# A change to a kernel

A Trainium2 kernel in raw Bass. Each change is traced through the code before it is run; then its result is given, and at the end why.

## The inputs

The reference program's inputs, by name, type and shape:

~~~text
x: float32 [4, 512, 512]
ctx_1024: float32 [4, 512, 256]
L0_attn_w_q: float32 [512, 512]
L0_attn_w_k: float32 [512, 512]
L0_attn_w_v: float32 [512, 512]
L0_attn_w_o: float32 [512, 512]
L0_xattn_in_proj_w: float32 [512, 256]
L0_xattn_conv_w: float32 [512, 4]
L0_xattn_conv_b: float32 [512]
L0_xattn_x_proj_w: float32 [48, 512]
L0_xattn_dt_proj_w: float32 [512, 16]
L0_xattn_dt_proj_b: float32 [512]
L0_xattn_A_log: float32 [512, 16]
L0_xattn_D: float32 [512]
L0_ffn_router_w: float32 [8, 512]
L0_ffn_w_gate: float32 [8, 352, 512]
L0_ffn_w_up: float32 [8, 352, 512]
L0_ffn_w_down: float32 [8, 512, 352]
~~~

## The kernel

This version passes the check below. Parts that the changes do not touch are left out, as marked.

~~~python
from contextlib import ExitStack
import concourse.bass as bass
from concourse import mybir
P = 128
NB, S, E = 4, 512, 512
KT = E // P
TOK = NB * S
TT = TOK // P
TB = S // P
HD, HG = 32, 4
NG = 4
NST = 16
# ... lines 13 to 15 left out
DR = 16
NBC = 2 * NST
XR = 3 * NBC + DR
TURNS = NB * NG
NE, FI = 8, 352
FK = 3
# ... lines 22 to 26 left out
KB = 1024
# ... lines 28 to 37 left out
F16 = mybir.dt.float16
MAX_STEP = [[m for m in range(16) if 1 + m // 3 == n] for n in range(NST)]
# ... lines 40 to 51 stand in the diff
    def turn(self, i, per):
        self.at, self.n, self.per = i * per + self.done, 0, per
    def ended(self, turns):
        assert self.n == self.per, (self.n, self.per)
        self.done, self.n, self.per = self.done + turns * self.per, 0, None
        self.at = self.done
    def mark(self, ins):
        ins.then_inc(self.sem, 1)
        self.n += 1
        if self.per is None:
            self.done, self.at, self.n = self.done + 1, self.done + 1, 0
        return self.at + self.n
    def link(self, ins):
        self.eng.wait_ge(self.sem, self.mark(ins))
def apart(eng, steps):
    eng.sem_inc(steps, 1)
def decoder_layer(nc, x, ctx_t, w_attn_t, in_w_t, ssm_par, xp_t, dt_w_t, router_t, wg_t, wu_t, wd_t,
                  k_square, k_sel, k_shift, k_head, k_route, out):
    x_tok = x.rearrange("b (t p) c -> b p t c", p=P)
    with ExitStack() as ctx:
        base = (nc.sbuf_base + 63) // 64 * 64
        def at(name, offset, shape, dt):
            return nc.alloc_sbuf_tensor_at(name, shape, dt, offset=base + int(offset))
        def psum(name, shape, dt):
            return ctx.enter_context(nc.psum_tensor(name, shape, dt))
        def sem(name):
            return ctx.enter_context(nc.semaphore(name))
        o = 0
        def take(name, shape, dt, size):
            nonlocal o
            t = at(name, o, shape, dt)
            o += size
# ... lines 84 to 92 stand in the diff
        q16 = take("q16", [P, S], BF16, KB)
        k16 = take("k16", [P, S], BF16, KB)
        vf = take("vf", [P, TB, HG, HD + 1], F32, 2112)
        pT = take("pT", [P, NPT, S], F32, NPT * 2 * KB)
        sp_ab = take("sp_ab", [P, S], F32, 2 * KB)
        sp_ex = take("sp_ex", [P, S], F32, 2 * KB)
        sp_u1 = take("sp_u1", [P, S], F32, 2 * KB)
        sp_one = take("sp_one", [P, 1], F32, 32)
        dt_wc = take("dt_wc", [XR, P], F32, 512)
        mT = take("mT", [P, S], BF16, KB)
        xqT = take("xqT", [P, KT, TOK], BF16, 16 * KB)
        scale_row = take("scale_row", [P, TOK], F32, 8 * KB)
        assert o <= 86 * KB, o
        f_junk = at("f_junk", 0, [P, KT, E], F32)
        f_xc = at("f_xc", 8 * KB, [P, TB, E], F32)
        f_xm = at("f_xm", 16 * KB, [P, TB, E], F32)
        f_xq = at("f_xq", 24 * KB, [P, TB, E], BF16)
        f_dg = at("f_dg", 28 * KB, [P, TB, P], F32)
# ... lines 111 to 125 stand in the diff
        j_x = at("j_x", 128 * KB, [P, TB, E], F32)
        wT = at("wT", 136 * KB, [P, 4, KT, E], BF16)
        j_q = at("j_q", 136 * KB, [P, TB, E], BF16)
        j_qT = at("j_qT", 140 * KB, [P, KT, S], BF16)
        j_m = at("j_m", 144 * KB, [P, 2, E], F32)
# ... lines 131 to 136 left out
        maskK = take("maskK", [P, P], BF16, 256)
        triB = take("triB", [P, P], BF16, 256)
# ... lines 139 to 145 stand in the diff
        wstat = take("wstat", [P, 3, 4], F32, 64)
        cqk = take("cqk", [P, 2], F32, 64)
# ... lines 148 to 168 left out
        assert o <= 198 * KB + 256, o / KB
        xd = at("xd", 199 * KB, [XR, TOK], F32)
# ... lines 171 to 177 stand in the diff
        wd = at("wd", 88 * KB, [P, NE, FK, E], F32)
        e_x = at("e_x", 136 * KB, [P, 2, E], F32)
# ... lines 180 to 212 left out
        assert o <= 146 * KB, o / KB
        iota_e = c_route[:, 0:TT * NE].rearrange("p (t e) -> p t e", e=NE)
# ... lines 215 to 224 stand in the diff
        d_x = [sem(f"d_x{i}") for i in range(NB)]
        d_zero, d_route = sem("d_zero"), sem("d_route")
        consts, zeroed = sem("consts"), sem("zeroed")
        wabs_done, wsum_done, wt_done = sem("wabs_done"), sem("wsum_done"), sem("wt_done")
        dve_steps, act_steps, pool_steps = sem("dve_steps"), sem("act_steps"), sem("pool_steps")
# ... lines 230 to 247 stand in the diff
        d_jx, j_used, j_quant, j_tr, j_trev, j_proj, j_x1, j_stats, j_rstd, j_silu, j_zt, j_gate = map(
            sem, ("d_jx", "j_used", "j_quant", "j_tr", "j_trev", "j_proj", "j_x1", "j_stats", "j_rstd",
                  "j_silu", "j_zt", "j_gate"))
        j_stats2, j_rstd2, j_nm2, j_norm, j_nt, j_ntev, j_lg, j_lgev = map(
            sem, ("j_stats2", "j_rstd2", "j_nm2", "j_norm", "j_nt", "j_ntev", "j_lg", "j_lgev"))
# ... lines 253 to 257 left out
        d_ey = [sem("d_ey0"), sem("d_ey1")]
        hi_done, w_split, e_hi = sem("hi_done"), sem("w_split"), sem("e_hi")
        e_tr, e_trev, e_g, e_silu, e_act, e_at, e_atev, e_d, e_dev = map(
            sem, ("e_tr", "e_trev", "e_g", "e_silu", "e_act", "e_at", "e_atev", "e_d", "e_dev"))
        vf_ones = sem("vf_ones")
# ... lines 263 to 268 stand in the diff
            def load_w(w):
                sp.dma_start(w_stage[:, w], w_attn_t[w].rearrange("(k p) o -> p k o", p=P)).then_inc(d_w[w], 16)
            def load_x(b):
                sp.dma_start(xa[:, b * TB:(b + 1) * TB], x_tok[b]).then_inc(d_x[b], 16)
            def load_ctx(b):
                sp.dma_start(f_ctx[:, b], ctx_t[b].rearrange("(k p) l -> p k l", p=P)).then_inc(d_ctx[b > 0], 16)
# ... lines 275 to 281 stand in the diff
            sp.dma_start(in_w[:], in_w_t.rearrange("(k p) o -> p k o", p=P)).then_inc(d_ssm, 16)
            load_ctx(0)
            sp.dma_start(dt_w[:], dt_w_t).then_inc(d_ssm, 16)
            sp.dma_start(xp_w[:], xp_t.rearrange("(g p) c -> p g c", p=P)).then_inc(d_ssm, 16)
            sp.dma_start(rw[:], router_t.rearrange("(k p) e -> p k e", p=P)).then_inc(d_const, 16)
            for w in range(1, 4):
                load_w(w)
            for b in range(1, NB):
                load_x(b)
                load_ctx(b)
# ... lines 292 to 297 stand in the diff
                    sp.dma_start(wd[:, e, 0:FK - 1], wd_t[e, 0:(FK - 1) * P].rearrange("(f p) o -> p f o", p=P)).then_inc(d_wd, 16)
                    sp.dma_start(wd[0:FL, e, FK - 1], wd_t[e, (FK - 1) * P:FI]).then_inc(d_wd, 16)
            for b in range(NB):
                sp.wait_ge(j_used, b + 1)
                sp.dma_start(j_x[:], x_tok[b]).then_inc(d_jx, 16)
# ... lines 303 to 323 left out
            for c in range(4):
                sp.wait_ge(d_out[c], 16 * (TT // 4))
        @block.gpsimd
        def _(pool):
            own = Chain(pool, pool_own)
            nc.gpsimd.memset(zeros[:], 0.0).then_inc(zeroed, 1)
# ... lines 330 to 351 stand in the diff
                    own.link(nc.gpsimd.tensor_tensor(sp_ab[:], sp_u1[:], sp_one[:, 0:1].broadcast_to([P, S]), ALU.subtract))
                elif part == 1:
                    own.link(nc.gpsimd.tensor_tensor(sp_ex[:], sp_ex[:], sp_ab[:], ALU.subtract))
                elif part == 2:
                    pool.wait_ge(dt_relu, i)
                    own.link(nc.gpsimd.tensor_tensor(sp_ab[:], sp_ex[:], du[:, par_], ALU.add))
                elif part == 3:
                    pool.wait_ge(dt_ln, i)
                    own.link(nc.gpsimd.tensor_tensor(delta[:, par_], delta[:, par_], sp_ab[:], ALU.add))
                    pool.sem_inc(dt_done, 1)
                else:
                    nc.gpsimd.tensor_tensor(du[:, par_], delta[:, par_], uy[:, nx], ALU.mult).then_inc(du_done, 1)
            pool.wait_ge(dt_u1, 1)
# ... lines 365 to 383 stand in the diff
                pool.wait_ge(j_stats, b + 1)
                nc.gpsimd.tensor_tensor(rstd[:], vare[:], halfs[:], ALU.pow).then_inc(j_rstd, 1)
            def rstd_2(b):
                pool.wait_ge(j_stats2, b + 1)
                nc.gpsimd.tensor_tensor(rs2[:, bass.ts(b, TB)], vare[:], halfs[:], ALU.pow).then_inc(j_rstd2, 1)
# ... lines 389 to 403 left out
            for t in range(TT):
                if t >= 4:
                    pool.wait_ge(o_done, t - 3)
                for j in range(2):
                    pool.indirect_dma_start(
                        out=o_r[:, t % 4, j], out_offset=None, in_=slots_y,
                        in_offset=bass.IndirectOffsetOnAxis(ap=slot[:, j, t:t + 1], axis=0)).then_inc(g_row[t % 4], 16)
# ... lines 411 to 417 stand in the diff
            def magnitudes(w):
                act.wait_ge(d_w[w], 16)
                own.link(nc.scalar.activation(f_junk[:], w_stage[:, w], ACT.Abs, accum_out=wstat[:, 0, w:w + 1]))
                act.sem_inc(wabs_done, 1)
            magnitudes(0)
            def take_in(b, g):
                act.wait_ge(f_in, b * NG + g + 1)
                nc.scalar.activation(f_xp[:, g, DC - 1:], bank[3 + g % 2][:], ACT.Copy).then_inc(f_inev, 1)
            def first_tap(b, g):
                act.wait_ge(f_inev, b * NG + g + 3)
# ... lines 428 to 447 stand in the diff
            def take_xd(b):
                act.wait_ge(f_xd, b + 1)
                nc.scalar.activation(xd[:, bass.ts(b, S)], bank[5][0:XR, :], ACT.Copy).then_inc(f_xdev, 1)
            def front(b, before):
# ... lines 452 to 461 left out
                if before is None:
# ... lines 463 to 477 stand in the diff
                                         bank[t % 2].bitcast(BF16)[:, 0:E].rearrange("p (k c) -> p k c", k=KT),
# ... lines 479 to 486 stand in the diff
                silu_u(b, 3)
            front(0, None)
            with act.Fori(0, NB - 1) as i:
# ... lines 490 to 505 left out
            act.wait_ge(f_silu, NB * NG + 2)
            nc.scalar.preload_act_table_set("natural_log_exp_and_others")
            own.link(nc.scalar.activation(negA[:], par[:, :, DC + 3:], ACT.Exp))
            own.link(nc.scalar.activation(negA[:], negA[:], ACT.Copy, scale=-1.0))
            for part in range(4):
# ... lines 511 to 537 stand in the diff
                        apart(act, act_steps)
                        nc.scalar.activation(q16[:], qf[:], ACT.Copy).then_inc(q16_done, 1)
                        act.wait_ge(k_ev, it + 1)
                        apart(act, act_steps)
                        nc.scalar.activation(k16[:], kf[:], ACT.Copy).then_inc(k16_done, 1)
                        act.wait_ge(v_ps, it + 1)
                        for t in range(TB):
                            ins = nc.scalar.activation(vf[:, t, :, 0:HD],
                                                       ps_v[:, t * P:(t + 1) * P].rearrange("p (h d) -> p h d", d=HD),
                                                       ACT.Identity, scale=dqv[:, bass.ds(b * TB + t, 1)])
                        ins.then_inc(v_ev, 1)
                    if n == 1:
                        nc.scalar.activation(dt_wc[:], dt_w[:, bass.ds((it + 1) % NG * P, P)], ACT.Copy).then_inc(dtw_ev, 1)
                    for hh in QZ_STEP.get(n, []):
                        nc.scalar.activation(qz[hh % 2][:], qf[:], ACT.Copy, scale=headm[:, hh:hh + 1]).then_inc(qz_done, 1)
# ... lines 553 to 558 stand in the diff
                        hh, kt = i // TB, i % TB
                        w = S - kt * P
# ... lines 561 to 567 stand in the diff
            act.sem_inc(main_done, 1)
# ... lines 569 to 573 left out
            def gate(b, t):
                nc.scalar.activation(j_z[:, t], xa[:, b * TB + t], ACT.Silu, bias=nmean[:, t:t + 1],
                                     scale=rstd[:, t:t + 1]).then_inc(j_silu, 1)
            def norm(b):
# ... lines 578 to 581 left out
                for t in range(TB):
                    act.wait_ge(j_nt, b * TB + t + 1)
                    nc.scalar.activation(j_n[:, t % 2], xa[:, b * TB + t], ACT.Identity,
                                         bias=nm2[:, bass.ds(b * TB + t, 1)],
                                         scale=rs2[:, bass.ds(b * TB + t, 1)]).then_inc(j_norm, 1)
# ... lines 587 to 656 left out
        def _(pe):
# ... lines 658 to 666 left out
            def project_in(b, g):
                pe.wait_ge(f_inev, b * NG + g + 1)
                for k in range(KC):
                    last = mm(bank[3 + g % 2][:], in_w[:, k, g * P:(g + 1) * P], f_ctx[:, b, k],
                              start=k == 0, stop=k == KC - 1)
                last.then_inc(f_in, 1)
            def project_xd(b):
                pe.wait_ge(f_silu, b * NG + NG + 2)
                pe.wait_ge(f_xdev, b + 1)
                for g in range(NG):
                    last = mm(bank[5][0:XR, :], xp_w[:, g], uy[:, b * NG + g], start=g == 0, stop=g == NG - 1)
                last.then_inc(f_xd, 1)
            def front(b, before):
# ... lines 680 to 685 left out
                for t in range(TB):
                    pe.wait_ge(f_quant, b * TB + t + 1)
                    pe.wait_ge(f_trev, b * TB + t + 1)
                    for k in range(KT):
                        last = nc.tensor.transpose(bank[t % 2].bitcast(BF16)[:, k * P:(k + 1) * P],
# ... lines 691 to 697 left out
            mm(bank[7][:, 0:3], onesF[:], wstat[:, 0, 1:], start=True, stop=True).then_inc(wsum_done, 1)
            pe.wait_ge(d_ctx[1], 16 * (NB - 1))
            with pe.Fori(0, NB - 1) as i:
                front(i + 1, i)
            pe.wait_ge(f_trev, TT + 2)
# ... lines 703 to 720 stand in the diff
                        last = mm(ps_y[:, t * P:(t + 1) * P], hC[:, n % NHC, t * P:(t + 1) * P], identF[:],
                                  start=n == 0 and t == 0, stop=n == NST - 1, is_transpose=True, skip_group_check=True)
                    last.then_inc(y_acc, 1)
# ... lines 724 to 755 left out
                def values(i):
                    hh, kt = i // TB, i % TB
                    pe.wait_ge(exp_done, it * 16 + i + 2)
                    if kt == 0 and hh >= 2:
                        pe.wait_ge(o_ev, it * HG + hh + 1)
                    for qt in range(kt, TB):
                        last = mm(ps_o[hh % 2][:, qt * (HD + 1):(qt + 1) * (HD + 1)], pT[:, i % NPT, (qt - kt) * P:(qt - kt + 1) * P],
# ... lines 763 to 775 stand in the diff
                            mm(ps_y[:, t * P:(t + 1) * P], Du[:, t * P:(t + 1) * P], identF[:], start=False, stop=False,
                               is_transpose=True, skip_group_check=True)
                    if n == 0:
# ... lines 779 to 781 left out
                        for k in range(KT):
                            last = mm(ps_misc[:], wT[:, 0, k, bass.ds(g * P, P)], xqT[:, k, bass.ds(b * S, S)],
# ... lines 784 to 786 left out
                        for k in range(KT):
                            last = mm(ps_k[:], wT[:, 1, k, bass.ds(g * P, P)], xqT[:, k, bass.ds(b * S, S)],
                                      start=k == 0, stop=k == KT - 1)
                        last.then_inc(k_ps, 1)
                        for t in range(TB):
                            for k in range(KT):
                                last = mm(ps_v[:, t * P:(t + 1) * P], xqT[:, k, bass.ds(b * S + t * P, P)],
# ... lines 794 to 797 left out
                    if n == MT_STEP:
                        pe.wait_ge(mhl_done, it + 1)
                        pe.wait_ge(dt_abs, it + 2)
                        for t in range(TB):
                            last = nc.tensor.transpose(ps_misc.bitcast(BF16)[0:2 * HG, t * P:(t + 1) * P],
# ... lines 803 to 808 left out
                    if n == 3:
                        pe.wait_ge(q_ev, it + 1)
# ... lines 811 to 820 stand in the diff
                    pe.wait_ge(j_quant, b * TB + t + 1)
                    pe.wait_ge(j_trev, b * TB + t + 1)
                    for k in range(KT):
                        last = nc.tensor.transpose(bank[t % 2].bitcast(BF16)[:, k * P:(k + 1) * P],
                                                   j_q[:, t, k * P:(k + 1) * P], identB[:])
                    last.then_inc(j_tr, 1)
            def project(b):
                for t in range(TB):
                    pe.wait_ge(j_trev, b * TB + t + 3)
                    pe.wait_ge(j_x1, b * TB + t + 1)
                    for k in range(KT):
                        last = mm(bank[2 + t % 2][:], j_qT[:, k, t * P:(t + 1) * P], wT[:, 3, k],
                                  start=k == 0, stop=k == KT - 1)
                    last.then_inc(j_proj, 1)
            def gate_t(b, tiles):
                for t in tiles:
                    pe.wait_ge(j_silu, b * TB + t + 1)
                    pe.wait_ge(j_gate, b * TB + (t - 1 if t == 3 else 1))
                    for k in range(KT):
                        last = nc.tensor.transpose(ps_z[t % 3][:, k * P:(k + 1) * P], j_z[:, t, k * P:(k + 1) * P],
                                                   identF[:])
                    last.then_inc(j_zt, 1)
            def route(b):
                def logits(t):
                    pe.wait_ge(j_ntev, b * TB + t + 3)
                    for k in range(KT):
                        last = mm(bank[7][:, t * NE:(t + 1) * NE], j_nT[:, t % 2, k * P:(k + 1) * P], rw[:, k],
# ... lines 848 to 894 left out
            def act_t(j, c):
                pe.wait_ge(e_act, j + 3)
                pe.wait_ge(e_atev, j + 1)
                for f in range(FK):
                    w = P if f < FK - 1 else FL
                    last = nc.tensor.transpose(bank[5][0:w, f * P:(f + 1) * P], e_a[:, c, f * P:f * P + w], identF[:])
                last.then_inc(e_at, 1)
            def down(j, c, e):
                pe.wait_ge(e_atev, j + 2)
                pe.wait_ge(e_dev, j + 1)
                for f in range(FK):
                    w = P if f < FK - 1 else FL
                    last = mm(bank[6 + c][:], e_aT[0:w, c, f], wd[0:w, e, f], start=f == 0, stop=f == FK - 1)
# ... lines 908 to 928 left out
        @block.vector
# ... lines 930 to 947 stand in the diff
                own.link(v.reciprocal(wstat[:, 2, r], wstat[:, 1, r]))
                for w in range(w_0, w_0 + ws):
                    own.link(v.tensor_scalar(w_stage[:, w], w_stage[:, w], wstat[:, 2, w:w + 1], 1.0, ALU.mult, ALU.min))
                    own.link(v.tensor_scalar(w_stage[:, w], w_stage[:, w], -1.0, ROUND, ALU.max, ALU.add))
# ... lines 952 to 962 left out
            def quantise_x(b):
# ... lines 964 to 974 left out
                for t in range(TB):
                    last = v.tensor_scalar(f_dg[:, t], identF[:], dq[:, bass.ds(b * TB + t, 1)], None, ALU.mult)
                last.then_inc(f_diag, 1)
            def convolve(b, g):
                dve.wait_ge(f_tap, b * NG + g + 1)
                for j in range(1, DC):
                    ins = v.scalar_tensor_tensor(out=f_cv[:, g % 2], in0=f_xp[:, g, j:j + S], scalar=par[:, g, j:j + 1],
                                                 in1=f_cv[:, g % 2], op0=ALU.mult, op1=ALU.add)
# ... lines 983 to 1000 stand in the diff
                convolve(b, 1)
# ... lines 1002 to 1013 left out
            for b in range(1, NB):
                dve.wait_ge(d_x[b], 16)
            with dve.Fori(0, NB - 1) as i:
                own.turn(i, FRONT_DVE)
# ... lines 1018 to 1048 stand in the diff
                    own.link(v.reciprocal(rden[:, hh], po[:, :, HD]))
# ... lines 1050 to 1064 stand in the diff
                                               in1=scale_row[:, bass.ts(b, S)], op0=ALU.mult, op1=ALU.mult).then_inc(q_ev, 1)
                        dve.wait_ge(k_ps, it + 1)
                        v.tensor_tensor(kf[:], ps_k[:], scale_row[:, bass.ts(b, S)], ALU.mult).then_inc(k_ev, 1)
# ... lines 1068 to 1071 left out
                    if n == 6:
                        dve.wait_ge(max_done, it * 16 + 16)
                        own.link(v.tensor_copy(mhl[:, :, 0:HG], mx[:]))
# ... lines 1075 to 1082 stand in the diff
            dve.sem_inc(main_done, 1)
            def stats(b, done):
                apart(dve, dve_steps)
# ... lines 1086 to 1281 left out
    a["k_sel"] = np.tile(np.eye(NBC, dtype=f), (3, 1))
# ... lines 1283 to 1299 left out
~~~

## The check

Each version is built for the chip and then run in the instruction-level simulator with its race detector on. The run must end, and the outputs must be finite and agree with the reference within bounds. A version can fail by a data race, a semaphore race, a deadlock, NaN or inf, wrong values, a read of memory that it has not written, or a refusal by the build. The simulator fills memory that was never written with NaN and refuses most reads of bytes that still belong to an earlier tile.

## Change 1, to the kernel above

~~~diff
--- before.py
+++ after.py
@@ -40,12 +40,14 @@
 AT_STEP = [[i for i in range(16) if 8 + i // 2 == n] for n in range(NST)]
 QZ_STEP = {3: [0], 4: [1], 10: [2], 12: [3]}
 HEAD_STEP = [11, 13, 14, NST]
-SUM_FIRST, SUM_LAST = 9, 14
-NSUM = SUM_LAST - SUM_FIRST + 1
-NACC = NST - NSUM
+DVE_DBU = [6, 7, 8, 9, 10, 11, 12, 13]
+POOL_DBU = [n for n in range(NST) if n not in DVE_DBU]
+NDV, NPL = len(DVE_DBU), len(POOL_DBU)
+LAG = 3
 DELTA_STEP = [7, 9, 10, 12, 13]
 MT_STEP = 7
-NDA, NBS, NH, NHC, NPT = 4, 4, 3, 4, 3
+NDA, NDB, NBB, NCC, NH, NHC, NPT = 2, 4, 4, 8, 4, 4, 3
+AHEAD = 3
 class Chain:
     def __init__(self, eng, sem):
         self.eng, self.sem, self.done, self.at, self.n, self.per = eng, sem, 0, 0, 0, None
@@ -84,9 +86,9 @@
             return t
         delta = take("delta", [P, 2, S], F32, 4 * KB)
         du = take("du", [P, 2, S], F32, 4 * KB)
-        dA = take("dA", [P, NDA, S], F32, NDA * 2 * KB)
-        dBu = take("dBu", [P, NDA, S], F32, NDA * 2 * KB)
-        Bs = take("Bs", [P, NBS, S], F32, NBS * 2 * KB)
+        dBu = take("dBu", [P, NDB, S], F32, NDB * 2 * KB)
+        Bs = [take(f"Bs{s}", [P, S], F32, 2 * KB) for s in range(AHEAD, NBB)]
+        Cs = [take(f"Cs{s}", [P, S], F32, 2 * KB) for s in range(AHEAD, NCC)]
         hC = take("hC", [P, NHC, S], F32, NHC * 2 * KB)
         qf = take("qf", [P, S], F32, 2 * KB)
         kf = take("kf", [P, S], F32, 2 * KB)
@@ -111,15 +113,13 @@
         f_ctx = at("f_ctx", 30 * KB, [P, NB, KC, S], F32)
         f_xp = at("f_xp", 46 * KB, [P, NG, S + DC - 1], F32)
         f_cv = at("f_cv", 55 * KB, [P, 2, S], F32)
-        f_r1 = at("f_r1", 134 * KB, [P, S], F32)
         uy = at("uy", 88 * KB, [P, TURNS, S], F32)
         w_stage = at("w_stage", 88 * KB, [P, 4, KT, E], F32)
-        bcs = at("bcs", 120 * KB, [3 * NBC, TOK], BF16)
-        dt_w = at("dt_w", 124 * KB, [XR, E], F32)
         in_w = at("in_w", 126 * KB, [P, KC, E], F32)
-        h = at("h", 126 * KB, [P, NH, S], F32)
+        h = at("h", 124 * KB, [P, NH, S], F32)
         xp_w = at("xp_w", 130 * KB, [P, NG, XR], F32)
-        Du = at("Du", 134 * KB, [P, S], F32)
+        dt_w = at("dt_w", 134 * KB, [XR, E], F32)
+        Du = sp_u1
         qz = [at("qz0", 86 * KB, [P, S], F32), at("qz1", 132 * KB, [P, S], F32)]
         zeros = at("zeros", 132 * KB, [P, E], F32)
         j_z = at("j_z", 120 * KB, [P, TB, E], F32)
@@ -139,7 +139,8 @@
         onesF = take("onesF", [P, P], F32, 512)
         onesB = take("onesB", [P, P], BF16, 256)
         headm = take("headm", [P, HG], F32, 32)
-        sel = take("sel", [3 * NBC, NBC, P], BF16, 8 * KB)
+        Cs = [take(f"Cs{s}", [P, S], F32, 2 * KB) for s in range(AHEAD)] + Cs
+        Bs = [take("Bs0", [P, S], F32, 2 * KB)] + [at(f"Bs{s}", (118 + 2 * s) * KB, [P, S], F32) for s in range(1, AHEAD)] + Bs
         shift = take("shift", [P, HG, P], BF16, KB)
         par = take("par", [P, NG, DC + 3 + NST], F32, 384)
         negA = take("negA", [P, NG, NST], F32, 256)
@@ -171,7 +172,6 @@
         j_n = at("j_n", 199 * KB, [P, 2, E], F32)
         j_nT = at("j_nT", 203 * KB, [P, 2, E], F32)
         c_sq = at("c_sq", 84 * KB, [P, 4, P], F32)
-        c_sel = at("c_sel", 86 * KB, [3 * NBC, NBC], F32)
         c_shift = at("c_shift", 199 * KB, [P, HG, P], F32)
         wg = at("wg", 0, [P, NE, KT, FI], F32)
         wu = at("wu", 44 * KB, [P, NE, KT, FI], F32)
@@ -215,10 +215,11 @@
         keep_c = c_route[:, TT * NE:2 * TT * NE].rearrange("p (e t) -> p e t", t=TT)
         tile_no = c_route[:, 2 * TT * NE:].rearrange("p (j e) -> p j e", e=NE)
         bank = [psum(f"bank{i}", [P, 512], F32) for i in range(8)]
-        ps_misc, ps_sc, ps_o, ps_y, ps_C, ps_B = bank[0], bank[1:3], [bank[0], bank[3]], bank[4], bank[5:7], bank[7]
+        ps_misc, ps_sc, ps_o, ps_y, ps_du, ps_dA = bank[0], bank[1:3], [bank[0], bank[3]], bank[4], bank[5], bank[6:8]
         ps_k, ps_v, ps_max = bank[1], bank[2], bank[1:4]
         ps_z = bank[4:7]
         slots_x = nc.dram_tensor("slots_x", (TILES * P, E), F32, kind="Internal").ap()
+        bc_rows = nc.dram_tensor("bc_rows", (NBC, TOK), F32, kind="Internal").ap()
         slots_y = nc.dram_tensor("slots_y", (TILES * P, E), F32, kind="Internal").ap()
         d_const, d_ssm, d_ctx = sem("d_const"), sem("d_ssm"), [sem("d_ctx0"), sem("d_ctx1")]
         d_w = [sem(f"d_w{i}") for i in range(4)]
@@ -230,18 +231,19 @@
         dve_own, act_own, pool_own = sem("dve_own"), sem("act_own"), sem("pool_own")
         f_stats, f_rstd, f_centred, f_quant, f_tr, f_trev, f_diag, f_row, f_rowev = map(
             sem, ("f_stats", "f_rstd", "f_centred", "f_quant", "f_tr", "f_trev", "f_diag", "f_row", "f_rowev"))
-        f_in, f_inev, f_conv, f_silu, f_xd, f_xdev, f_split = map(
-            sem, ("f_in", "f_inev", "f_conv", "f_silu", "f_xd", "f_xdev", "f_split"))
-        f_tap, bc_1, bc_2, rest_1, rest_2 = map(sem, ("f_tap", "bc_1", "bc_2", "rest_1", "rest_2"))
+        f_in, f_inev, f_conv, f_silu, f_xd, f_xdev, f_tap = map(
+            sem, ("f_in", "f_inev", "f_conv", "f_silu", "f_xd", "f_xdev", "f_tap"))
+        d_rows = [sem(f"d_rows{b}") for b in range(NB)]
+        d_B = [sem(f"d_B{s}") for s in range(NBB)]
+        d_C = [sem(f"d_C{s}") for s in range(NCC)]
         dt_ps, dt_abs, dt_exp, dt_u1, dt_ln, dt_relu, dt_done, du_done = map(
             sem, ("dt_ps", "dt_abs", "dt_exp", "dt_u1", "dt_ln", "dt_relu", "dt_done", "du_done"))
-        dA_done, B_ps, B_ev, dBu_done, scan_done, C_ps, hC_done, y_acc, y_ev, Du_done = map(
-            sem, ("dA_done", "B_ps", "B_ev", "dBu_done", "scan_done", "C_ps", "hC_done", "y_acc",
+        dA_done, dBu_pool, dBu_dve, dup_done, scan_done, hC_done, y_acc, y_ev, Du_done = map(
+            sem, ("dA_done", "dBu_pool", "dBu_dve", "dup_done", "scan_done", "hC_done", "y_acc",
                   "y_ev", "Du_done"))
         q_ps, q_ev, k_ps, k_ev, v_ps, v_ev, s_ps, max_done, mhl_done, mT_ps, mT_ev = map(
             sem, ("q_ps", "q_ev", "k_ps", "k_ev", "v_ps", "v_ev", "s_ps", "max_done", "mhl_done",
                   "mT_ps", "mT_ev"))
-        sum_done = sem("sum_done")
         q16_done, k16_done, qz_done = sem("q16_done"), sem("k16_done"), sem("qz_done")
         st_ps, exp_done, pv_done, o_ev, dtw_ev = map(sem, ("st_ps", "exp_done", "pv_done", "o_ev", "dtw_ev"))
         main_done = sem("main_done")
@@ -263,6 +265,16 @@
         g_row = [sem(f"g_row{i}") for i in range(4)]
         o_done = sem("o_done")
         d_out = [sem(f"d_out{i}") for i in range(4)]
+        def wait_dBu(eng, it, n):
+            before, n = n // NST, n % NST
+            if n in DVE_DBU:
+                eng.wait_ge(dBu_dve, it * NDV + (before + 1) * NDV + DVE_DBU.index(n) + 1)
+            else:
+                eng.wait_ge(dBu_pool, it * NPL + (before + 1) * NPL + POOL_DBU.index(n) + 1)
+        def wait_B(eng, it, n):
+            eng.wait_ge(d_B[n % NBB], it * (NST // NBB * 16) + (n // NBB + 1) * 16)
+        def wait_C(eng, it, n):
+            eng.wait_ge(d_C[n % NCC], it * (NST // NCC * 16) + (n // NCC + 1) * 16)
         block = ctx.enter_context(nc.Block())
         @block.sync
         def _(sp):
@@ -275,7 +287,6 @@
             load_w(0)
             sp.dma_start(c_sq[:], k_square.rearrange("k p c -> p k c")).then_inc(d_const, 16)
             load_x(0)
-            sp.dma_start(c_sel[:], k_sel).then_inc(d_const, 16)
             sp.dma_start(c_shift[:], k_shift).then_inc(d_const, 16)
             sp.dma_start(headm[:], k_head).then_inc(d_const, 16)
             sp.dma_start(par[:], ssm_par.rearrange("(g p) c -> p g c", p=P)).then_inc(d_ssm, 16)
@@ -292,6 +303,34 @@
             sp.wait_ge(zeroed, 1)
             sp.dma_start(slots_x.rearrange("(t p) c -> p t c", p=P),
                          zeros[:, None, :].broadcast_to([P, TILES, E])).then_inc(d_zero, 16)
+            def load_B(n, b):
+                sp.dma_start(Bs[n % NBB][:], bc_rows[n:n + 1, bass.ds(b * S, S)].broadcast_to([P, S])).then_inc(d_B[n % NBB], 16)
+            def load_C(n, b):
+                sp.dma_start(Cs[n % NCC][:], bc_rows[NST + n:NST + n + 1, bass.ds(b * S, S)].broadcast_to([P, S])).then_inc(d_C[n % NCC], 16)
+            for b in range(NB):
+                sp.wait_ge(f_xdev, b + 2)
+                sp.dma_start(bc_rows[:, b * S:(b + 1) * S], xd[0:NBC, b * S:(b + 1) * S]).then_inc(d_rows[b], 16)
+                if b == 0:
+                    sp.wait_ge(d_rows[0], 16)
+                    for n in range(AHEAD):
+                        load_B(n, 0)
+                        load_C(n, 0)
+            for b in range(1, NB):
+                sp.wait_ge(d_rows[b], 16)
+            sp.wait_ge(f_silu, NB * NG + 2)
+            sp.wait_ge(f_trev, TT + 2)
+            sp.wait_ge(f_rowev, NB + 1)
+            def load_turn(it, steps):
+                for n in steps:
+                    k = n + AHEAD
+                    b = (it + k // NST) // NG
+                    wait_dBu(sp, it, k - NBB)
+                    load_B(k % NST, b)
+                    sp.wait_ge(hC_done, it * NST + k + 1)
+                    load_C(k % NST, b)
+            with sp.Fori(0, TURNS - 1) as it:
+                load_turn(it, range(NST))
+            load_turn(TURNS - 1, range(NST - AHEAD))
             sp.wait_ge(main_done, 4)
             def load_wd(experts):
                 for e in experts:
@@ -330,22 +369,14 @@
             nc.gpsimd.memset(onesF[:], 1.0).then_inc(consts, 1)
             nc.gpsimd.memset(onesB[:], 1.0).then_inc(consts, 1)
             own.link(nc.gpsimd.memset(halfs[:], -0.5))
-            pool.sem_inc(dBu_done, NBS)
+            pool.sem_inc(hC_done, NCC)
+            pool.sem_inc(dBu_pool, NPL)
             def deviation(b):
                 pool.wait_ge(f_stats, b + 1)
                 nc.gpsimd.tensor_tensor(rstd[:], vare[:], halfs[:], ALU.pow).then_inc(f_rstd, 1)
             deviation(0)
             with pool.Fori(0, NB - 1) as i:
                 deviation(i + 1)
-                cols = bass.ts(i, S)
-                pool.wait_ge(bc_1, i + 1)
-                apart(pool, pool_steps)
-                nc.gpsimd.tensor_tensor(f_r1[0:3 * NBC], xd[0:3 * NBC, cols], bcs[:, cols], ALU.subtract).then_inc(rest_1, 1)
-                pool.wait_ge(bc_2, i + 1)
-                apart(pool, pool_steps)
-                nc.gpsimd.tensor_tensor(f_r1[2 * NBC:3 * NBC], f_r1[2 * NBC:3 * NBC], bcs[2 * NBC:, cols],
-                                        ALU.subtract).then_inc(rest_2, 1)
-                pool.wait_ge(rest_2, i + 1)
             def softplus_end(nx, par_, i, part):
                 if part == 0:
                     pool.wait_ge(dt_u1, i)
@@ -365,19 +396,36 @@
             own.link(nc.gpsimd.memset(sp_one[:], 1.0))
             for part in range(5):
                 softplus_end(0, 0, 1, part)
-            with pool.Fori(0, TURNS // 2) as pair:
-              own.turn(pair, 8)
-              for c in range(2):
-                it = pair * 2 + c
-                pool.wait_ge(du_done, it + 1)
+            def drive(it, n, c):
+                wait_B(pool, it, n)
+                pool.wait_ge(scan_done, it * NST + n - NDB + 1 + NDB)
+                nc.gpsimd.tensor_tensor(dBu[:, n % NDB], du[:, c], Bs[n % NBB][:], ALU.mult).then_inc(dBu_pool, 1)
+            def times_C(it, n):
+                pool.wait_ge(scan_done, it * NST + n + 1 + NDB)
+                wait_C(pool, it, n)
+                pool.wait_ge(y_acc, it * NST + n - NHC + 1 + NHC)
+                nc.gpsimd.tensor_tensor(hC[:, n % NHC], h[:, n % NH], Cs[n % NCC][:], ALU.mult).then_inc(hC_done, 1)
+            def turn(it, c, last):
                 for n in range(NST):
-                    pool.wait_ge(B_ev, it * NST + n + 2)
-                    pool.wait_ge(scan_done, it * NST + n + 1)
-                    nc.gpsimd.tensor_tensor(dBu[:, n % NDA], du[:, c], Bs[:, n % NBS],
-                                            ALU.mult).then_inc(dBu_done, 1)
+                    if n + 1 in POOL_DBU:
+                        drive(it, n + 1, c)
+                    if n == NST - 1 and not last:
+                        pool.wait_ge(du_done, it + 2)
+                        drive(it + 1, 0, 1 - c)
+                    if n >= 1:
+                        times_C(it, n - 1)
                     if n in DELTA_STEP:
                         softplus_end((it + 1) % TURNS, 1 - c, it + 2, DELTA_STEP.index(n))
-            own.ended(TURNS // 2)
+                times_C(it, NST - 1)
+            pool.wait_ge(du_done, 1)
+            drive(0, 0, 0)
+            with pool.Fori(0, TURNS // 2 - 1) as pair:
+                own.turn(pair, 8)
+                turn(pair * 2, 0, False)
+                turn(pair * 2 + 1, 1, False)
+            own.ended(TURNS // 2 - 1)
+            turn(TURNS - 2, 0, False)
+            turn(TURNS - 1, 1, True)
             pool.wait_ge(du_done, TURNS + 1)
             pool.sem_inc(main_done, 1)
             def rstd_1(b):
@@ -411,7 +459,7 @@
         @block.scalar
         def _(act):
             own = Chain(act, act_own)
-            for free, count in ((B_ev, 1), (exp_done, 1), (y_ev, 1), (f_trev, 2), (f_rowev, 1), (f_inev, 2),
+            for free, count in ((exp_done, 1), (y_ev, 1), (f_trev, 2), (f_rowev, 1), (f_inev, 2),
                                 (f_xdev, 1), (f_silu, 2), (j_trev, 2), (j_ntev, 2), (d_ey[0], 16),
                                 (d_ey[1], 16)):
                 act.sem_inc(free, count)
@@ -428,20 +476,6 @@
                 act.wait_ge(f_silu, b * NG + g + 1)
                 nc.scalar.activation(f_cv[:, g % 2], f_xp[:, g, 0:S], ACT.Identity, bias=par[:, g, DC:DC + 1],
                                      scale=par[:, g, 0:1]).then_inc(f_tap, 1)
-            def bc_first(b):
-                act.wait_ge(f_xdev, b + 2)
-                apart(act, act_steps)
-                nc.scalar.activation(bcs[:, bass.ts(b, S)], xd[0:3 * NBC, bass.ts(b, S)], ACT.Copy).then_inc(bc_1, 1)
-            def bc_second(b):
-                act.wait_ge(rest_1, b + 1)
-                apart(act, act_steps)
-                for rows in (slice(NBC, 2 * NBC), slice(2 * NBC, 3 * NBC)):
-                    ins = nc.scalar.activation(bcs[rows, bass.ts(b, S)], f_r1[rows], ACT.Copy)
-                ins.then_inc(bc_2, 1)
-            def bc_third(b):
-                act.wait_ge(rest_2, b + 1)
-                apart(act, act_steps)
-                nc.scalar.activation(bcs[2 * NBC:, bass.ts(b, S)], f_r1[2 * NBC:3 * NBC], ACT.Copy).then_inc(f_split, 1)
             def silu_u(b, g):
                 act.wait_ge(f_conv, b * NG + g + 1)
                 nc.scalar.activation(uy[:, b * NG + g], f_cv[:, g % 2], ACT.Silu).then_inc(f_silu, 1)
@@ -463,15 +497,12 @@
                     magnitudes(1)
                 else:
                     take_xd(before)
-                    bc_first(before)
                 silu_u(b, 0)
                 first_tap(b, 2)
                 silu_u(b, 1)
                 first_tap(b, 3)
                 if before is None:
                     magnitudes(2)
-                else:
-                    bc_second(before)
                 for t in range(TB):
                     act.wait_ge(f_tr, b * TB + t + 1)
                     nc.scalar.activation(xqT[:, :, bass.ds(b * S + t * P, P)],
@@ -479,8 +510,6 @@
                                          ACT.Copy).then_inc(f_trev, 1)
                 if before is None:
                     magnitudes(3)
-                else:
-                    bc_third(before)
                 act.wait_ge(f_row, b + 1)
                 nc.scalar.activation(scale_row[:, bass.ts(b, S)], bank[2][:], ACT.Copy).then_inc(f_rowev, 1)
                 silu_u(b, 2)
@@ -511,27 +540,25 @@
                 softplus_mid(0, 1, 0, part)
             take_xd(NB - 1)
             act.wait_ge(d_zero, 16)
-            act.wait_ge(f_split, NB)
             act.wait_ge(vf_ones, 1)
-            act.wait_ge(B_ps, 1)
-            nc.scalar.activation(Bs[:, 0], ps_B[:], ACT.Copy).then_inc(B_ev, 1)
             act.wait_ge(dt_done, 1)
             for n in range(2):
-                nc.scalar.activation(dA[:, n], delta[:, 0], ACT.Exp, scale=negA[:, 0, n:n + 1]).then_inc(dA_done, 1)
+                nc.scalar.activation(ps_dA[n][:], delta[:, 0], ACT.Exp, scale=negA[:, 0, n:n + 1]).then_inc(dA_done, 1)
+            act.wait_ge(du_done, 1)
+            nc.scalar.activation(ps_du[:], du[:, 0], ACT.Copy).then_inc(dup_done, 1)
             with act.Fori(0, TURNS) as it:
                 b, g = it // NG, it % NG
                 for n in range(NST):
-                    act.wait_ge(B_ps, it * NST + n + 2)
-                    act.wait_ge(dBu_done, it * NST + n + 2)
-                    nc.scalar.activation(Bs[:, (n + 1) % NBS], ps_B[:], ACT.Copy).then_inc(B_ev, 1)
                     if n == NST - 2:
                         act.wait_ge(dt_done, it + 2)
-                    act.wait_ge(scan_done, it * NST + n + 3)
+                    act.wait_ge(scan_done, it * NST + n + 2 - NDA + 1 + NDB)
                     nx = it if n < NST - 2 else it + 1
-                    nc.scalar.activation(dA[:, (n + 2) % NDA], delta[:, nx % 2], ACT.Exp,
+                    apart(act, act_steps)
+                    nc.scalar.activation(ps_dA[(n + 2) % NDA][:], delta[:, nx % 2], ACT.Exp,
                                          scale=negA[:, nx % NG, (n + 2) % NST:(n + 2) % NST + 1]).then_inc(dA_done, 1)
                     if n == 0:
-                        act.wait_ge(y_acc, it * NACC + NHC)
+                        act.wait_ge(dt_done, it + 1)
+                        apart(act, act_steps)
                         nc.scalar.activation(Du[:], uy[:, it], ACT.Identity,
                                              scale=par[:, g, DC + 2:DC + 3]).then_inc(Du_done, 1)
                         act.wait_ge(q_ev, it + 1)
@@ -553,6 +580,8 @@
                     if n == MT_STEP:
                         act.wait_ge(mT_ps, it + 1)
                         nc.scalar.activation(mT[0:2 * HG], ps_misc.bitcast(BF16)[0:2 * HG, 0:S], ACT.Copy).then_inc(mT_ev, 1)
+                    if n == 6:
+                        act.wait_ge(y_acc, it * NST + 3 + NHC)
                     if 4 <= n < 8:
                         softplus_mid((it + 1) % NG, it + 2, (it + 1) % 2, n - 4)
                     for i in AT_STEP[n]:
@@ -561,7 +590,11 @@
                         act.wait_ge(st_ps, it * 16 + i + 1)
                         act.wait_ge(pv_done, it * 16 + (i + 1 if i else NPT))
                         nc.scalar.activation(pT[:, i % NPT, 0:w], ps_sc[i % 2][:, 0:w], ACT.Exp).then_inc(exp_done, 1)
-                act.wait_ge(y_acc, it * NACC + NACC + NHC)
+                act.wait_ge(du_done, it + 2)
+                act.wait_ge(dBu_dve, it * NDV + 2 * NDV)
+                apart(act, act_steps)
+                nc.scalar.activation(ps_du[:], du[:, (it + 1) % 2], ACT.Copy).then_inc(dup_done, 1)
+                act.wait_ge(y_acc, it * NST + NST + NHC)
                 apart(act, act_steps)
                 nc.scalar.activation(uy[:, it], ps_y[:], ACT.Copy).then_inc(y_ev, 1)
             act.wait_ge(y_ev, TURNS + 1)
@@ -703,18 +736,12 @@
             mm(ps_misc[:], dt_w[:, 0:P], xd[:, 0:S], start=True, stop=True).then_inc(dt_ps, 1)
             project_xd(NB - 1)
             pe.wait_ge(f_xdev, NB + 1)
-            pe.wait_ge(f_split, 1)
             pe.wait_ge(wt_done, 4)
             pe.wait_ge(vf_ones, 1)
-            mm(ps_B[:], sel[:, 0], bcs[:, 0:S], start=True, stop=True).then_inc(B_ps, 1)
             with pe.Fori(0, TURNS) as it:
                 b, g = it // NG, it % NG
-                pe.wait_ge(f_split, (it + 1) % TURNS // NG + 1)
                 def accumulate(n):
-                    if n == SUM_LAST:
-                        pe.wait_ge(sum_done, it * NSUM + NSUM + 1)
-                    else:
-                        pe.wait_ge(hC_done, it * NST + n + 3)
+                    pe.wait_ge(hC_done, it * NST + n + 1 + NCC)
                     if n == 0:
                         pe.wait_ge(y_ev, it + 1)
                     for t in range(TB):
@@ -763,13 +790,8 @@
                                   vf[:, kt, hh], start=kt == 0 and qt == 0, stop=kt == qt, skip_group_check=True)
                     last.then_inc(pv_done, 1)
                 for n in range(NST):
-                    pe.wait_ge(B_ev, it * NST + n + 2)
-                    b_n = b if n < NST - 1 else (it + 1) % TURNS // NG
-                    mm(ps_B[:], sel[:, (n + 1) % NST], bcs[:, bass.ds(b_n * S, S)], start=True, stop=True).then_inc(B_ps, 1)
-                    pe.wait_ge(hC_done, it * NST + n + 1)
-                    mm(ps_C[n % 2][:], sel[:, NST + n], bcs[:, bass.ds(b * S, S)], start=True, stop=True).then_inc(C_ps, 1)
-                    if 2 <= n < SUM_FIRST + 1:
-                        accumulate(n - 2)
+                    if n >= LAG:
+                        accumulate(n - LAG)
                     if n == 4:
                         pe.wait_ge(Du_done, it + 1)
                         for t in range(TB):
@@ -811,10 +833,11 @@
                         pe.wait_ge(dtw_ev, it + 1)
                         mm(ps_misc[:], dt_wc[:], xd[:, bass.ds((it + 1) % TURNS // NG * S, S)],
                            start=True, stop=True).then_inc(dt_ps, 1)
-                accumulate(14)
+                accumulate(NST - 3)
+                accumulate(NST - 2)
                 values(15)
-                accumulate(15)
-            pe.wait_ge(y_acc, TURNS * NACC + NHC)
+                accumulate(NST - 1)
+            pe.wait_ge(y_acc, TURNS * NST + NHC)
             pe.sem_inc(main_done, 1)
             def rows_t(b):
                 for t in range(TB):
@@ -930,18 +953,17 @@
         def _(dve):
             own = Chain(dve, dve_own)
             v = nc.vector
-            for free, count in ((scan_done, NDA), (hC_done, 2), (o_ev, 2), (sum_done, 1), (j_x1, 2), (j_gate, 1), (j_used, 1),
+            for free, count in ((scan_done, NDB), (dBu_dve, NDV), (o_ev, 2), (j_x1, 2), (j_gate, 1), (j_used, 1),
                                 (j_lgev, 1), (e_trev, 1), (e_act, 2), (e_atev, 1), (e_dev, 2)):
                 dve.sem_inc(free, count)
             own.link(v.memset(f_xp[:, :, 0:DC - 1], 0.0))
-            dve.wait_ge(d_const, 80)
+            dve.wait_ge(d_const, 64)
             v.tensor_copy(identF[:], c_sq[:, 0])
             v.tensor_copy(identB[:], c_sq[:, 0])
             v.tensor_copy(maskQ[:], c_sq[:, 1])
             v.tensor_copy(maskK[:], c_sq[:, 2])
             v.tensor_copy(triB[:], c_sq[:, 3])
-            v.tensor_copy(shift[:], c_shift[:])
-            v.tensor_copy(sel[:], c_sel[:, :, None].broadcast_to([3 * NBC, NBC, P])).then_inc(consts, 1)
+            v.tensor_copy(shift[:], c_shift[:]).then_inc(consts, 1)
             def ternary(ws, sums, w_0):
                 r = slice(w_0, w_0 + ws)
                 own.link(v.tensor_scalar(wstat[:, 1, r], sums, 1.0 / (E * E), 1e-5, ALU.mult, ALU.max))
@@ -983,18 +1005,6 @@
                     if j < DC - 1:
                         own.link(ins)
                 ins.then_inc(f_conv, 1)
-            def split_bc(b):
-                dve.wait_ge(f_xdev, b + 2)
-                apart(dve, dve_steps)
-                cols = bass.ts(b, S)
-                own.link(v.tensor_copy(bcs[:, cols], xd[0:3 * NBC, cols]))
-                own.link(v.tensor_tensor(f_r1[0:3 * NBC], xd[0:3 * NBC, cols], bcs[:, cols], ALU.subtract))
-                apart(dve, dve_steps)
-                own.mark(v.tensor_copy(bcs[NBC:2 * NBC, cols], f_r1[NBC:2 * NBC]))
-                own.link(v.tensor_copy(bcs[2 * NBC:, cols], f_r1[2 * NBC:3 * NBC]))
-                own.link(v.tensor_tensor(f_r1[2 * NBC:3 * NBC], f_r1[2 * NBC:3 * NBC], bcs[2 * NBC:, cols], ALU.subtract))
-                apart(dve, dve_steps)
-                v.tensor_copy(bcs[2 * NBC:, cols], f_r1[2 * NBC:3 * NBC]).then_inc(f_split, 1)
             def front(b):
                 stats_x(b)
                 convolve(b, 0)
@@ -1018,31 +1028,16 @@
                 front(i + 1)
             own.ended(NB - 1)
             own.link(v.tensor_scalar(dqv[:], dq[:], wstat[:, 1, 2:3], None, ALU.mult))
-            split_bc(NB - 1)
             v.memset(mT[:], 0.0)
             v.memset(vf[:, :, :, HD:], 1.0).then_inc(vf_ones, 1)
             with dve.Fori(0, TURNS) as it:
                 own.turn(it, 1 + HG)
                 b, g = it // NG, it % NG
-                def times_C(n):
-                    dve.wait_ge(scan_done, it * NST + n + 1 + NDA)
-                    dve.wait_ge(C_ps, it * NST + n + 1)
-                    before = n - NHC + (NST if n < NHC else 0)
-                    if SUM_FIRST - 1 <= before < SUM_LAST:
-                        if n < NHC:
-                            dve.wait_ge(sum_done, it * NSUM + 1)
-                        else:
-                            dve.wait_ge(sum_done, it * NSUM + before - SUM_FIRST + 3)
-                    elif n < NHC:
-                        dve.wait_ge(y_acc, it * NACC + NHC - (NST - 1 - before))
-                    else:
-                        dve.wait_ge(y_acc, it * NACC + NHC + before + 1)
-                    v.tensor_tensor(hC[:, n % NHC], h[:, n % NH], ps_C[n % 2][:], ALU.mult).then_inc(hC_done, 1)
-                def add_before(n):
-                    dve.wait_ge(hC_done, it * NST + n + 3)
-                    if n > SUM_FIRST:
-                        dve.wait_ge(sum_done, it * NSUM + n - SUM_FIRST + 1)
-                    v.tensor_tensor(hC[:, n % NHC], hC[:, n % NHC], hC[:, (n - 1) % NHC], ALU.add).then_inc(sum_done, 1)
+                def drive(n):
+                    wait_B(dve, it, n)
+                    dve.wait_ge(dup_done, it + 1)
+                    dve.wait_ge(scan_done, it * NST + n - NDB + 1 + NDB)
+                    v.tensor_tensor(dBu[:, n % NDB], ps_du[:], Bs[n % NBB][:], ALU.mult).then_inc(dBu_dve, 1)
                 def head_out(hh):
                     dve.wait_ge(pv_done, it * 16 + (hh + 1) * TB + NPT)
                     po = ps_o[hh % 2][:, 0:TB * (HD + 1)].rearrange("p (t d) -> p t d", d=HD + 1)
@@ -1050,15 +1045,13 @@
                     v.tensor_tensor(xa[:, bass.ts(b, TB), bass.ds(g * P + hh * HD, HD)], po[:, :, 0:HD],
                                     rden[:, hh, :, None].broadcast_to([P, TB, HD]), ALU.mult).then_inc(o_ev, 1)
                 for n in range(NST):
-                    dve.wait_ge(hC_done, it * NST + (n if n else 2))
+                    if n + 1 in DVE_DBU:
+                        drive(n + 1)
+                    dve.wait_ge(hC_done, it * NST + n - NH + 1 + NCC)
                     dve.wait_ge(dA_done, it * NST + n + 1)
-                    dve.wait_ge(dBu_done, it * NST + n + 1 + NBS)
-                    v.tensor_tensor_scan(h[:, n % NH], dA[:, n % NDA], dBu[:, n % NDA], 0.0,
+                    wait_dBu(dve, it, n)
+                    v.tensor_tensor_scan(h[:, n % NH], ps_dA[n % NDA][:], dBu[:, n % NDB], 0.0,
                                          ALU.mult, ALU.add).then_inc(scan_done, 1)
-                    if n >= 1:
-                        times_C(n - 1)
-                    if SUM_FIRST <= n - 2 <= SUM_LAST:
-                        add_before(n - 2)
                     if n == 0:
                         dve.wait_ge(q_ps, it + 1)
                         v.scalar_tensor_tensor(out=qf[:], in0=ps_misc[:], scalar=cqk[:, 0:1],
@@ -1075,8 +1068,6 @@
                         v.tensor_tensor(mhl[:, :, HG:], mx[:], mhl[:, :, 0:HG], ALU.subtract).then_inc(mhl_done, 1)
                     if n in HEAD_STEP:
                         head_out(HEAD_STEP.index(n))
-                add_before(NST - 2)
-                times_C(NST - 1)
                 head_out(HG - 1)
             own.ended(TURNS)
             dve.wait_ge(o_ev, TURNS * HG + 2)
~~~

### Trace

1. The hunks, in order.
- Constants: NSUM/NACC go; DVE_DBU (8 steps), POOL_DBU (8), LAG, AHEAD=3 and new ring depths (NDA 2, NDB 4, NBB 4, NCC 8, NH 4, NHC 4).
- SBUF takes: dA and the `Bs` ring go; one `Bs` slot and five `Cs` slots come, ahead of hC.
- Aliases: f_r1 and bcs go; dt_w moves to 134 KB; h grows at 124 KB; `Du = sp_u1`.
- `sel` is replaced by Cs0-2 and Bs0; Bs1, Bs2 sit at 120 and 122 KB; c_sel goes.
- PSUM: banks 5-7 become ps_du and ps_dA; bc_rows is a new DRAM tensor.
- Semaphores: the split set goes; d_rows, d_B, d_C, dBu_pool, dBu_dve, dup_done come, with three wait helpers.
- SP: c_sel load goes; row store and B/C loads come.
- Pool: split work goes; `drive` and `times_C` come.
- ACT: bc_* and the Bs copies go; dA goes to PSUM; ps_du copies come.
- PE: B and C broadcasts go; every step accumulates.
- DVE: d_const 64, split_bc goes, half of dBu comes, C multiply and sums go.

2. Constants of DMA. Before, `d_const` counted c_sq, c_sel, c_shift, headm, rw: 5 × 16 = 80. Without c_sel it is 64, matching `dve.wait_ge(d_const, 64)`. The later `consts` increment moves to the shift copy, so its count is kept.

3. Space in the first region. Lines 84 to 92 are all visible in the diff, so the offsets can be formed. Before: delta 4, du 4, dA 8, dBu 8, Bs 8, hC 8 = 40 KB, and qf begins at 40 KB. After: delta 4, du 4, dBu 8, Bs3 2, Cs3-7 10, hC 8 = 36 KB. Everything from qf on moves down 4096 bytes. After the change: qf 36 KB, kf 38, q16 40, k16 41, vf 42, pT 44 KB+64, sp_ab 50 KB+64, sp_ex 52 KB+64, sp_u1 54 KB+64, sp_one 56 KB+64, dt_wc 56 KB+96, mT 56 KB+608, xqT 57 KB+608, scale_row 73 KB+608, end 81 KB+608. `assert o <= 86 * KB` holds.

4. Does the slide push a long-lived tensor into a front-phase alias? The front aliases have fixed offsets: `f_cv = at("f_cv", 55 * KB, [P, 2, S], F32)` covers 55 to 59 KB, slot 0 at 55-57 KB, slot 1 at 57-59 KB. Before, mT lay at 60 KB+608 and xqT at 61 KB+608, both clear of f_cv. Now mT (57952 to 58976 bytes) covers the end of slot 0 and the start of slot 1 (58368 on), and xqT starts at 58976 while slot 1 ends at 60416. The overlap with xqT is 1440 bytes: xqT k=0, tokens 0 to 719, on f_cv slot 1 columns 152 to 511.

5. Are both live together? In ACT's `front(0, None)`: `silu_u(b, 1)`, `first_tap(b, 3)`, then for t the copy into `xqT[:, :, bass.ds(b * S + t * P, P)]` gated by `f_tr`, then `silu_u(b, 2)` and `silu_u(b, 3)`. `first_tap(0, 3)` writes f_cv slot 1. The xqT copies for b=0 then write tokens 0 to 511 at k=0, bytes 58976 to 60000, all within slot 1. Afterwards `silu_u(0, 3)` reads slot 1 as the group-3 convolution. DVE's `convolve(0, 3)` updates that slot after f_tap count 4, which the tap just before the copies raises.

6. Does f_tr order the copies after convolve(0, 3)? f_tr follows f_quant, set in quantise_x on DVE; the place of convolve(b, 3) in DVE's front is left out. If it comes after quantise_x, the copy and the DVE updates are unordered. If it comes before, silu_u(0, 3) still reads trampled values. In both orders front(1)'s first_tap(1, 1) overwrites xqT of batch 0, and the projections read it later. The contents are wrong in any case.

7. A race that needs no hidden order: DVE after its front loop now has `own.link(... dqv ...)` and then `v.memset(mT[:], 0.0)`. The removed `split_bc(NB - 1)` had opened with `dve.wait_ge(f_xdev, b + 2)`; nothing printed replaces it. Its last front ends with convolve work on group 3 at the latest, which raises `f_conv`; ACT's `silu_u(3, 3)` waits `f_conv >= 16` and reads f_cv slot 1. mT covers slot 1 columns 0 to 151 (58368 to 58976). No DVE wait on f_silu stands between the last convolve and the memset in the printed lines; the dqv link is on DVE's own semaphore. The Trainium skill's architecture page says engines have separate instruction streams that synchronise only through semaphores, so the memset may land before or during the ACT read. Nothing closes this.

8. Other moved bytes. `sp_one` now lies in f_cv slot 0, but its memset follows `pool.wait_ge(dt_u1, 1)`, reached only after ACT passed `act.wait_ge(f_silu, NB * NG + 2)`; that closes. vf now lies over f_ctx (42 KB up), read by PE projections that precede the last convolves through f_in and f_inev; this one is ordered.

9. B and C slots. sel's 8 KB becomes Cs0-2 plus Bs0, also 8 KB. Bs1 and Bs2 at 120-124 KB meet neither w_stage (ends 120 KB) nor h (starts 124 KB). Slots 3 and above, over f_xm, f_xq and f_dg, are loaded only after f_silu, f_trev and f_rowev on SP.

10. Ring waits. For it=0, load_turn n=0: k=3, `wait_dBu(sp, 0, -1)` gives before=-1, n=15, a POOL step: 0 + 0 + 8 = 8, met by `pool.sem_inc(dBu_pool, NPL)`. C: hC_done >= 4, met by the initial 8. n=1: k=4 reuses Bs0, waits step 0's product: dBu_pool 9. `wait_B` for n=4 wants 32, the second load. At n=15, k=18: hC_done >= it*16+19, that is 11 products done. No cycle appears.

11. Operands. Pool's `drive` and `times_C` take SBUF only. DVE's `drive` reads ps_du plus SBUF, and the scan ps_dA plus SBUF: one PSUM tensor each, within the PSUM page's limit. ps_dA alternates banks 6 and 7 under scan_done it*NST+n+2-NDA+1+NDB, so bank reuse waits for the scan that read it. No build refusal appears.

12. `Du = sp_u1`: the Du write at n=0 waits dt_done it+1, after the softplus reads; sp_u1 is rewritten at n >= 4 of ACT only after y_acc it*16+3+NHC, that is step 2's accumulate issued after Du is read at PE n=4 (accumulate(2) runs at n=5). Closed.

13. Weighing: the 4 KB slide puts mT and the head of xqT onto f_cv, in use through the front. Corrupted values follow as well, but the conflicting accesses come earlier in the run: the unsynchronised mT memset against silu_u(3, 3), and probably the xqT copies against convolve(0, 3). With the race detector on, a data race is the forecast first failure; wrong values or NaN are the runners-up.

Verdict before the run: it fails with a data race (chance of passing: 4 in 100).

### Result

The version failed with a data race.

~~~text
RaceCondition: Single-core race (core 0)
READ(f_cv_80) without proper synchronization with prior op WRITE(xqT_71) which is Activation instruction #18, but this READ is only synchronized with Activation instructions through #16.
Prior Instruction I-1535 : ACT Activation wait:S[f_tr]>=1 out=[dt.bfloat16@xqT_71_set:[[8192, 128], [2048, 4], [1, 128]]] in=[dt.bfloat16@bank0_set:[[1024, 128], [1, 512]], 0, 1, 0] func=ActivationFunctionType.Copy  update:S[f_trev]++1
Current Instruction I-4251 : DVE TensorScalarPtr wait:S[f_tap]>=4 out=[dt.float32@f_cv_80_set+512:[[1024, 128], [1, 512]]] in=[dt.float32@f_xp_79_set+1546:[[2060, 128], [1, 512]], dt.float32@par_113_set+70:[[92, 128], [1, 1]], dt.float32@f_cv_80_set+512:[[1024, 128], [1, 512]]] op0=AluOpType.mult reverse0=False op1=AluOpType.add reverse1=False apply_transpose=False is_tensor_scalar_addr=False is_scalar_tensor_tensor=True is_tensor_tensor_scan=False negate_second_output=False  update:S[dve_own]++1
~~~

## Trying a fix

Steps 3 to 5 found this fault. Activation instruction #18 is the `xqT` write, waiting `f_tr` 1; `convolve(0, 3)` reads `f_cv` at +512 elements, slot 1, waiting only `f_tap` 4. Restoring the lost 4096 bytes before `qf` clears `xqT` and step 7's `mT` together.

~~~diff
--- before.py
+++ after.py
@@ -91,4 +91,5 @@
         Cs = [take(f"Cs{s}", [P, S], F32, 2 * KB) for s in range(AHEAD, NCC)]
         hC = take("hC", [P, NHC, S], F32, NHC * 2 * KB)
+        o += 4 * KB
         qf = take("qf", [P, S], F32, 2 * KB)
         kf = take("kf", [P, S], F32, 2 * KB)
~~~

`qf` starts at 40 KB again, so `mT` starts at 60 KB+608 and `xqT` at 61 KB+608, above the 59 KB end of `f_cv`. The region ends at 85 KB+608, within the assert at 86 KB. The rings below 36 KB do not move. The remaining risk is a second fault in the new rings, or in `Du` sharing `sp_u1`, where the left-out `softplus_mid` likely writes it only from n = 6. Their printed waits and counts hold. Chance of passing: 80 in 100.

The patched version failed with a data race.

~~~text
RaceCondition: Single-core race (core 0)
WRITE(bank5) without proper synchronization with prior op READ(bank5) which is Activation instruction #99, but this WRITE is only synchronized with Activation instructions through #98.
Prior Instruction I-1704 : ACT Activation wait:S[f_xd]>=4 out=[dt.float32@xd_138_set+1536:[[2048, 112], [1, 512]]] in=[dt.float32@bank5_set:[[512, 112], [1, 512]], 0, 1, 0] func=ActivationFunctionType.Copy  update:S[f_xdev]++1
Current Instruction I-1711 : ACT Activation wait:S[du_done]>=1 out=[dt.float32@bank5_set:[[512, 128], [1, 512]]] in=[dt.float32@du_50_set:[[1024, 128], [1, 512]], 0, 1, 0] func=ActivationFunctionType.Copy  update:S[dup_done]++1
~~~

### A second try, on top of the first

The first fault is gone; a second one that it hid now shows. Activation #99 is `take_xd(NB - 1)`, which waits `f_xd` 4, reads bank5 and raises `f_xdev`. The change made bank5 `ps_du` as well, and its first copy waits only `du_done` 1. That wait proves Activation complete through #98, so nothing orders the write after the read on the same engine. The `take_xd` calls for the four batches add 4 to the count of 1 that ACT adds at the start, so `f_xdev` reaches `NB + 1` = 5 when #99 ends. The copy has to wait for that. In the turns, the later `ps_du` copies wait `dBu_dve`, which follows DVE's read and hence the earlier copy, and the `ps_dA` writes wait `scan_done`. Neither repeats the slip.

~~~diff
--- before.py
+++ after.py
@@ -546,4 +546,5 @@
             for n in range(2):
                 nc.scalar.activation(ps_dA[n][:], delta[:, 0], ACT.Exp, scale=negA[:, 0, n:n + 1]).then_inc(dA_done, 1)
+            act.wait_ge(f_xdev, NB + 1)
             act.wait_ge(du_done, 1)
             nc.scalar.activation(ps_du[:], du[:, 0], ACT.Copy).then_inc(dup_done, 1)
~~~

The new wait asks for 5, and ACT has issued all five increments of `f_xdev` by then, so it can neither deadlock nor pass early; PE already waits for the same count. Within ACT it orders the bank5 write after #99. No space or other count changes. The remaining risk is a further hidden race inside the turns or after them, where lines are left out; the ring waits and `Du` on `sp_u1` hold as far as printed. Chance of passing: 77 in 100.

The patched version passed the check.

The run confirms that both edits together clear both reported races; the first edit alone did not pass, the second was not run alone, and the patched version was not run on a chip. The patch cures the faults. It leaves 4 KB of the freed space unused and keeps the new rings and split multiplies. The first try named the rings and `Du` as the remaining risk and missed the first `ps_du` copy, which lacked a wait. Its `softplus_mid` timing was a guess at left-out lines. No run shows that a chip would meet the second fault: both accesses are on ACT, whose queue is FIFO, and two other activations stand between them.

## Why change 1 failed

The rule, from the first message: a read must be synchronised with an earlier write of its bytes, under whatever tensor name. In the passing kernel placement alone protected `xqT`. The second message gives the same rule within ACT: program order alone does not order one activation's write after an earlier activation's read. Before the change PE, not ACT, wrote bank 5 next, behind its own `f_xdev` wait.

A chip would be harmed too (not run): `first_tap(1, 1)` rewrites slot 1 over batch 0's `xqT`, which the projections read later.

The trace in hindsight. The forecast was right. Steps 3 to 6 decided it.

False: step 9, "over f_xm, f_xq and f_dg": the slots end at 28 KB, where `f_dg` begins. Unsupported: step 12, "rewritten at n >= 4 of ACT only after y_acc": that wait stands under `if n == 6`, and the left-out `softplus_mid` decides which part writes `sp_u1`.

Steps 6 and 7 leaned on the left-out `front`; the first message settles step 6. Step 7's `mT` memset was never reported by a run; the patched version removes that overlap by placement. The trace did not consider that `ps_du` reuses the bank that `take_xd` reads, which is the second fault.

To carry over. When a change resizes buffers allocated by a running offset, recompute in bytes every later buffer against the fixed-offset aliases of the same region. Then check, for each new overlap, which semaphore orders the two lifetimes, including waits that left with removed code. Do the same for each PSUM bank that gets a new name, also between two instructions of one engine.
